# A change to a kernel

A Trainium2 kernel in raw Bass. Each change is traced through the code before it is run; then its result is given, and at the end why.

## The inputs

The reference program's inputs, by name, type and shape:

~~~text
x: float32 [8, 256, 256]
ctx_1024: float32 [8, 256, 256]
mask_BxS2_bk0: bool [8, 256]
mask_BxS2_ff1: float32 [8, 256]
g_xattn: float32 [2]
g_ffn: float32 [2]
L0_xattn_ln_x_w: float32 [256]
L0_xattn_ln_x_b: float32 [256]
L0_xattn_ln_l_w: float32 [256]
L0_xattn_ln_l_b: float32 [256]
L0_xattn_Wq: float32 [256, 512]
L0_xattn_Wkv: float32 [256, 1024]
L0_xattn_q_scale: float32 [64]
L0_xattn_k_scale: float32 [64]
L0_xattn_Wo: float32 [512, 256]
L0_xattn_ln_o_w: float32 [256]
L0_xattn_ln_o_b: float32 [256]
L0_ffn_Wq: float32 [256, 1024]
L0_ffn_bq: float32 [1024]
L0_ffn_Wk: float32 [256, 1024]
L0_ffn_bk: float32 [1024]
L0_ffn_Wv: float32 [256, 1024]
L0_ffn_bv: float32 [1024]
L0_ffn_Wr: float32 [256, 16]
L0_ffn_br: float32 [16]
L0_ffn_Wo: float32 [256, 256]
L0_ffn_bo: float32 [256]
L1_xattn_wq: float32 [256, 256]
L1_xattn_wk: float32 [256, 256]
L1_xattn_wv: float32 [256, 256]
L1_xattn_ln_gamma: float32 [256]
L1_xattn_ln_beta: float32 [256]
L1_xattn_dense_w: float32 [256, 256]
L1_xattn_dense_b: float32 [256]
L1_ffn_gate_w: float32 [256, 8]
L1_ffn_experts: float32 [8, 256, 256]
~~~

## The kernel

This version passes the check below. Parts that the changes do not touch are left out, as marked.

~~~python
from contextlib import ExitStack
import concourse.bass as bass
from concourse import mybir
F32 = mybir.dt.float32
F16 = mybir.dt.float16
I32 = mybir.dt.int32
U32 = mybir.dt.uint32
U8 = mybir.dt.uint8
ALU = mybir.AluOpType
ACT = mybir.ActivationFunctionType
AX = mybir.AxisListType.X
P = 128
B, S, D = 8, 256, 256
NT = S // P
ND = D // P
HA, DH = 8, 64
INNER = HA * DH
KV = 2 * S
KT = KV // P
UNITS = HA * NT
OFF = 1e30
NH_B, NA_B = 16, 4
ROW_B = 7 * DH + 2
BIAS_B = 11 * DH
HC, DC = 16, 16
HP_C = P // DC
E, M = 8, 32
SINKHORN = 8
class Chain:
    def __init__(self, eng, sem):
        self.eng, self.sem, self.base, self.n = eng, sem, 0, 0
    def step(self, ins):
        self.n += 1
        return ins.then_inc(self.sem, 1)
    def wait(self):
        if isinstance(self.base, int) and self.base + self.n <= 0:
            return
        self.eng.wait_ge(self.sem, self.base + self.n)
    def mark(self):
        self.per, self.n = self.n, 0
        return self.per
    def leave(self, base):
        self.base, self.n = 0, base
def need(eng, sem, value):
    if isinstance(value, int) and value <= 0:
        return
    eng.wait_ge(sem, value)
def build(nc, io, stages=4):
    with ExitStack() as ctx:
        def sb(name, shape, dt=F32):
            return ctx.enter_context(nc.sbuf_tensor(name, shape, dt))
        def sem(name):
            return ctx.enter_context(nc.semaphore(name))
        pe_, dve_, act_, pool_ = nc.tensor, nc.vector, nc.scalar, nc.gpsimd
        banks = [ctx.enter_context(nc.psum_tensor(f"bank{i}", [P, 512], F32)) for i in range(8)]
        def bank16(i):
            return banks[i][:, :].bitcast(F16)
        def heads(ap):
            return ap.rearrange("p (h d) -> p h d", d=DH)
        def across(ap, n):
            return ap.unsqueeze(2).broadcast_to([P, ap.shape[1], n])
# ... lines 62 to 80 left out
        ident = sb("ident", [P, P])
# ... lines 82 to 84 left out
        mask8 = sb("mask8", [P, B, S], U8)
        gates = sb("gates", [P, 4])
        wq_a = carve([P, ND, INNER], F32, h_flat, taken_h)
        wkv_a = carve([P, ND, 2 * INNER])
        wo_a = carve([P, INNER // P, D], F32, h_flat, taken_h)
# ... lines 90 to 96 left out
        xn_a = carve([P, KT, D])
        xT_a = carve([P, ND, KV])
# ... lines 99 to 107 left out
        mask_row = sb("mask_row", [P, KV])
# ... lines 109 to 114 left out
        o_a = carve([P, INNER], F32, h_flat, taken_h)
        oT_a = carve([P, INNER // P, P], F32, h_flat, taken_h)
        stat_o = sb("stat_o", [P, 6])
        mv_o = sb("mv_o", [P, 2])
        rstd_o = sb("rstd_o", [P, 2])
        y_a = carve([P, D], F32, h_flat, taken_h)
# ... lines 121 to 206 left out
        x_in = [sem(f"x_in{i}") for i in range(4)]
        c_in = [sem(f"c_in{i}") for i in range(4)]
        w_in = sem("w_in"); w2_in = sem("w2_in"); small_in = sem("small_in")
# ... lines 210 to 217 left out
        a_pT = [sem("a_pT_dve"), sem("a_pT_act")]; a_pv = sem("a_pv")
        a_on = sem("a_on"); a_oT_ps = sem("a_oT_ps"); a_oT = sem("a_oT"); a_wo_ps = sem("a_wo_ps")
# ... lines 220 to 292 left out
            def rstd(b):
                need(pool, c_var, b + 1)
                ch.step(pool_.tensor_tensor(rstd_c[:, 1, :], mv_c[:, :, 1], eps6[:, 0:6], ALU.add))
                ch.wait()
                ch.step(pool_.tensor_tensor(rstd_c[:, 0, :], rstd_c[:, 1, :], half[:, 0:6], ALU.pow))
                ch.wait()
                ch.step(pool_.tensor_tensor(rstd_c[:, 1, :], rstd_c[:, 0, :], mv_c[:, :, 0], ALU.mult))
                ch.wait()
                pool_.tensor_tensor(rstd_c[:, 1, :], rstd_c[:, 1, :], minus1[:, 0:6], ALU.mult).then_inc(c_rstd, 1)
# ... lines 302 to 306 left out
            def out_rstd(b):
                need(pool, c_yvar, b + 1)
                ch.step(pool_.tensor_tensor(rstd_y[:, 0, :], mv_y[:, :, 1], eps6[:, 0:NT], ALU.add))
                ch.wait()
                pool_.tensor_tensor(rstd_y[:, 1, :], rstd_y[:, 0, :], half[:, 0:NT], ALU.pow).then_inc(c_yrstd, 1)
            def residual(b):
                need(pool, c_yg, b + 1)
                ch.step(pool_.tensor_tensor(y_c[:, :, :], y_c[:, :, :],
                                            gated_rows[:, 1:2, :].broadcast_to([P, NT, D]), ALU.add))
                ch.wait()
                pool.sem_inc(held_pool, 1)
                xt = x_all[:, bass.ds(NT * b, NT), :]
                pool_.tensor_tensor(xt, xt, y_c[:, :, :], ALU.add).then_inc(c_x, 1)
# ... lines 320 to 342 left out
        def dve_late(dve, ch):
            def hold(semaphore, value):
                dve.wait_ge(semaphore, value)
                if not isinstance(value, int):
                    dve.sem_inc(held, 1)
# ... lines 348 to 383 left out
                def low(j):
                    need(dve, b_hi, NA_B * b + j + 1)
                    w, bank = head_w[:, par, j, :], banks[j % 2]
                    dve_.scalar_tensor_tensor(q_low[:, j, :], bank[:, 0:S], w[:, BIAS_B:BIAS_B + 1], q_high[:, j, :],
                                              ALU.add, ALU.subtract)
                    kl = k_both[DH:P, j, :]
                    dve_.scalar_tensor_tensor(kl, bank[DH:P, S:2 * S], w[DH:P, BIAS_B + 1:BIAS_B + 2], kl,
                                              ALU.add, ALU.subtract).then_inc(b_lo, 1)
                def maximum(j):
                    need(dve, b_s_ps, NA_B * b + j + 1)
                    dve_.tensor_reduce(negmax_b[:, j, :], banks[2 + j % 2][:, :].rearrange("p (t n) -> p t n", n=S),
                                       AX, ALU.max, negate=True).then_inc(b_max, 1)
                def copy_pT(j):
                    need(dve, b_pT_ps, NA_B * b + j + 1)
                    need(dve, b_pv, NA_B * b + j - 1)
                    dve_.tensor_copy(probsT[:, j % 2, :], banks[4 + j % 2][:, :]).then_inc(b_pT[0], 1)
# ... lines 400 to 437 left out
            def stats(b):
                need(dve, c_q_ps, b + 1)
                for t in range(NT):
                    ch.step(dve_.bn_stats(stat_c[:, t, :], banks[1][:, D * t:D * t + D]))
                need(dve, c_kv_ps, b + 1)
                for t in range(NT):
                    for w in range(2):
                        ch.step(dve_.bn_stats(stat_c[:, 2 + 2 * t + w, :], banks[2 + t][:, D * w:D * w + D]))
                hold(dve_steps, ch.base + ch.n)
                if not isinstance(b, int) or b:
                    hold(c_kvn, b)
                for i in range(6):
                    last = dve_.bn_aggr(mv_c[:, i, :], stat_c[:, i, :])
                last.then_inc(c_var, 1)
# ... lines 452 to 463 left out
            def own_queries(b):
                need(dve, c_relu, b + 1)
                dve_.tensor_scalar(qpT_c[:, :, :], qpT_c[:, :, :], 1e-6, None, ALU.add).then_inc(c_qp, 1)
                need(dve, c_qp, b + 1)
                need(dve, c_num_ps, b)
# ... lines 469 to 484 left out
            def own_sums(b):
# ... lines 486 to 495 left out
                last.then_inc(c_kvm, 1)
            def divide(b):
                need(dve, c_num_ps, b + 1)
                for dt in range(ND):
                    num = banks[6 + dt][:, 0:DC * (DC + 1)].rearrange("p (n e) -> p n e", e=DC + 1)
                    ch.step(dve_.tensor_scalar(den_c[:, dt, :], num[:, :, DC], 1e-6, None, ALU.add))
                ch.wait()
                ch.step(dve_.reciprocal(den_c[:, :, :], den_c[:, :, :]))
                ch.wait()
                need(dve, c_aT_ps, b)
                for dt in range(ND):
                    num = banks[6 + dt][:, 0:DC * (DC + 1)].rearrange("p (n e) -> p n e", e=DC + 1)
                    last = dve_.tensor_tensor(att_c[:, dt, :].rearrange("p (n e) -> p n e", e=DC), num[:, :, 0:DC],
                                              across(den_c[:, dt, :], DC), ALU.mult)
                last.then_inc(c_att, 1)
            def out_stats(b):
                need(dve, c_y_ps, b + 1)
                need(dve, c_x, b)
                ch.step(dve_.tensor_tensor(y_c[:, :, :], banks[5][:, :].rearrange("p (t n) -> p t n", n=D),
                                           norm_rows[:, 2:3, :].broadcast_to([P, NT, D]), ALU.add))
                ch.wait()
                for t in range(NT):
                    ch.step(dve_.bn_stats(stat_y[:, t, :], y_c[:, t, :]))
                hold(dve_steps, ch.base + ch.n)
                for t in range(NT):
                    last = dve_.bn_aggr(mv_y[:, t, :], stat_y[:, t, :])
                last.then_inc(c_yvar, 1)
            def out_norm(b):
                need(dve, c_yrstd, b + 1)
                for t in range(NT):
                    ch.step(dve_.tensor_scalar(y_c[:, t, :], y_c[:, t, :], mv_y[:, t, 0:1], rstd_y[:, 1, t:t + 1],
                                               ALU.subtract, ALU.mult))
                ch.wait()
                dve_.tensor_tensor(y_c[:, :, :], y_c[:, :, :], gated_rows[:, 0:1, :].broadcast_to([P, NT, D]),
                                   ALU.mult).then_inc(c_yg, 1)
            def turn(i, first=True, second=True, third=True):
                if second:
                    norm_q(i + 1)
# ... lines 534 to 630 left out
            for b in range(B):
                dve.wait_ge(e_o_ps, b + 1)
                xt = x_all[:, NT * b:NT * b + NT, :]
                dve_.scalar_tensor_tensor(xt, banks[2 + b % 2][:, :].rearrange("p (t n) -> p t n", n=D), gates[:, 3:4],
                                          xt, ALU.mult, ALU.add).then_inc(e_x, 1)
        def act_late(act):
            def copy_hT(n, sums):
# ... lines 638 to 644 left out
            def attend(b, par):
                def high(j):
                    need(act, b_qk_ps, NA_B * b + j + 1)
                    w, bank = head_w[:, par, j, :], banks[j % 2]
                    act_.activation(q_high[:, j, :], bank[:, 0:S], ACT.Identity, bias=w[:, BIAS_B:BIAS_B + 1])
                    act_.activation(k_both[:, j, :], bank[:, S:2 * S], ACT.Identity,
                                    bias=w[:, BIAS_B + 1:BIAS_B + 2]).then_inc(b_hi, 1)
                def exps(j):
                    need(act, b_max, NA_B * b + j + 1)
                    need(act, b_pT_ps, NA_B * b + j - 1)
                    for t in range(NT):
                        last = act_.activation(probs[:, j % 2, S * t:S * t + S], banks[2 + j % 2][:, S * t:S * t + S],
                                               ACT.Exp, bias=negmax_b[:, j, t:t + 1], scale=1.0,
                                               accum_out=rowsum_b[:, t, j:j + 1])
                    last.then_inc(b_ex, 1)
                def copy_pT(j):
                    need(act, b_pT_ps, NA_B * b + j + 1)
                    need(act, b_pv, NA_B * b + j - 1)
                    act_.activation(probsT[:, j % 2, :], banks[4 + j % 2][:, :], ACT.Copy).then_inc(b_pT[1], 1)
                high(0)
                high(1)
# ... lines 666 to 687 left out
            def copy_ctxT(b):
                need(act, c_cT_ps, b + 1)
                act_.activation(ctxT[:, :, :], banks[0][:, :].rearrange("p (k n) -> p k n", n=S), ACT.Copy)\
                    .then_inc(c_cT, 1)
# ... lines 692 to 713 left out
            def copy_attT(b):
                need(act, c_aT_ps, b + 1)
                act_.activation(attT_c[:, :, :], banks[5][:, :].rearrange("p (k n) -> p k n", n=S), ACT.Copy)\
                    .then_inc(c_aT, 1)
            def turn(i, first=True, second=True, third=True):
                if second:
                    norm_kv(i + 1)
# ... lines 721 to 737 left out
            for b in range(B):
                act.wait_ge(e_xg_ps, b + 1)
                act_.activation(xgT[:, :, :, b, :], banks[b % 2][:, :].rearrange("p (a e m) -> p a e m", a=ND, m=M),
                                ACT.Copy).then_inc(e_xg, 1)
            for e in range(1, E, 2):
                act.wait_ge(e_yT_ps, e + 1)
                act_.activation(yT[:, :, :, e, :], banks[4 + e % 4][:, :].rearrange("p (a b m) -> p a b m", a=ND, m=M),
                                ACT.Copy).then_inc(e_yT[1], 1)
            for b in range(B):
                act.wait_ge(e_y_ps, b + 1)
# ... lines 748 to 754 left out
        def pe_late(pe):
# ... lines 756 to 786 left out
                def scores_of(j):
                    need(pe, b_lo, NA_B * b + j + 1)
                    need(pe, b_ex, NA_B * b + j - 1)
                    for t in range(NT):
                        for v, q in enumerate((q_high, q_low)):
                            last = pe_.matmul(banks[2 + j % 2][:, S * t:S * t + S], q[:, j, P * t:P * t + P],
                                              k_both[:, j, :], start=v == 0, stop=v == 1)
                    last.then_inc(b_s_ps, 1)
                def transposes_p(j):
                    need(pe, b_ex, NA_B * b + j + 1)
                    need(pe, b_pT[j % 2], NA_B // 2 * b + j // 2)
                    for t in range(NT):
                        for k in range(NT):
                            last = pe_.transpose(banks[4 + j % 2][:, S * k + P * t:S * k + P * t + P],
                                                 probs[:, j % 2, S * t + P * k:S * t + P * k + P], ident[:, :])
                    last.then_inc(b_pT_ps, 1)
                def values(j):
                    need(pe, b_pT[j % 2], NA_B // 2 * b + j // 2 + 1)
                    if j == 0:
                        need(pe, b_v, b + 1)
                        need(pe, b_x, b)
                    for t in range(NT):
                        for k in range(NT):
                            at = D * t + DH * j
                            last = pe_.matmul(banks[7][:, at:at + DH],
                                              probsT[:, j % 2, S * k + P * t:S * k + P * t + P],
                                              v_b[:, k, DH * j:DH * j + DH], start=k == 0, stop=k == NT - 1)
                    last.then_inc(b_pv, 1)
# ... lines 815 to 860 left out
            def project(b, par):
                need(pe, c_cur, b + 1)
                for k in range(ND):
                    for t in range(NT):
                        last = pe_.transpose(banks[0][:, S * k + P * t:S * k + P * t + P],
                                             ctx_b[:, par, t, P * k:P * k + P], ident[:, :])
                last.then_inc(c_cT_ps, 1)
                for t in range(NT):
                    for k in range(ND):
                        last = pe_.matmul(banks[1][:, D * t:D * t + D], hT[:, par, k, P * t:P * t + P],
                                          w_c[:, 0, k, :], start=k == 0, stop=k == ND - 1)
                last.then_inc(c_q_ps, 1)
                need(pe, c_cT, b + 1)
                need(pe, c_kvn, b)
                for t in range(NT):
                    for k in range(ND):
                        last = pe_.matmul(banks[2 + t][:, :], ctxT[:, k, P * t:P * t + P], w_c[:, 1:3, k, :],
                                          start=k == 0, stop=k == ND - 1)
                last.then_inc(c_kv_ps, 1)
# ... lines 880 to 905 left out
            def transposes_att(b):
# ... lines 907 to 911 left out
                last.then_inc(c_aT_ps, 1)
            def out_project(b):
                need(pe, c_aT, b + 1)
                for t in range(NT):
                    for k in range(ND):
                        last = pe_.matmul(banks[5][:, D * t:D * t + D], attT_c[:, k, P * t:P * t + P],
                                          dense_c[:, k, :], start=k == 0, stop=k == ND - 1)
                last.then_inc(c_y_ps, 1)
            def turn(i, par, first=True, second=True, third=True):
                if third:
                    numerators(i)
# ... lines 923 to 1016 left out
        tok = "b (t p) d -> p (b t) d"
        rows = "(t p) n -> p t n"
        @block.sync
        def _(sp):
            x_v, c_v = io["x"].rearrange(tok, p=P), io["ctx_1024"].rearrange(tok, p=P)
            for i in range(4):
                sp.dma_start(c_all[:, 4 * i:4 * i + 4, :], c_v[:, 4 * i:4 * i + 4, :]).then_inc(c_in[i], 16)
                sp.dma_start(x_all[:, 4 * i:4 * i + 4, :], x_v[:, 4 * i:4 * i + 4, :]).then_inc(x_in[i], 16)
                if i == 0:
                    sp.dma_start(wkv_a[:, :, :], io["L0_xattn_Wkv"].rearrange(rows, p=P)).then_inc(w_in, 16)
                    sp.dma_start(wq_a[:, :, :], io["L0_xattn_Wq"].rearrange(rows, p=P)).then_inc(w_in, 16)
                if i == 1:
                    sp.dma_start(wo_a[:, :, :], io["L0_xattn_Wo"].rearrange(rows, p=P)).then_inc(w2_in, 16)
            sp.dma_start(head_tab[:, :, 0:6 * DH], io["head_weights"]).then_inc(b_in, 16)
            sp.dma_start(head_tab[:, :, 6 * DH:7 * DH],
                         io["L0_ffn_bv"].rearrange("(h d) -> h d", d=DH).unsqueeze(0).broadcast_to([P, NH_B, DH]))\
                .then_inc(b_in, 16)
            sp.dma_start(head_tab[:, :, 7 * DH:ROW_B], io["head_biases"]).then_inc(b_in, 16)
            sp.dma_start(w_router[:, :, :], io["L0_ffn_Wr"].rearrange(rows, p=P)).then_inc(b_in, 16)
            sp.dma_start(b_router[:, :], io["L0_ffn_br"].unsqueeze(0).broadcast_to([B, NH_B])).then_inc(b_in, 16)
            sp.dma_start(wo_b[:, :, :], io["L0_ffn_Wo"].rearrange(rows, p=P)).then_inc(b_in, 16)
            sp.dma_start(bo_b[:, :], io["L0_ffn_bo"].unsqueeze(0).broadcast_to([P, D])).then_inc(b_in, 16)
            for i, w in enumerate(("wq", "wk", "wv")):
                sp.dma_start(w_c[:, i, :, :], io[f"L1_xattn_{w}"].rearrange(rows, p=P)).then_inc(c_w_in, 16)
            sp.dma_start(dense_c[:, :, :], io["L1_xattn_dense_w"].rearrange(rows, p=P)).then_inc(c_w_in, 16)
            for i, w in enumerate(("ln_gamma", "ln_beta", "dense_b")):
                sp.dma_start(norm_rows[:, i, :], io[f"L1_xattn_{w}"].unsqueeze(0).broadcast_to([P, D]))\
                    .then_inc(c_w_in, 16)
            sp.dma_start(norm_cols[:, :, :], io["norm_cols"]).then_inc(c_w_in, 16)
            sp.dma_start(em[:, :], io["em"]).then_inc(c_w_in, 16)
            sp.dma_start(w_gate[:, :, :], io["L1_ffn_gate_w"].rearrange(rows, p=P)).then_inc(e_in, 16)
            sp.wait_ge(r_chosen, 1)
            sp.dma_start(chosen[0:1, :], chosen8[:, :]).then_inc(r_sent, 16)
            if stages > 3:
                sp.wait_ge(b_sel, B)
                sp.dma_start(w_exp[:, :, :, :], io["L1_ffn_experts"].rearrange("e (t p) n -> p e t n", p=P))\
                    .then_inc(e_in, 16)
            out_v = io["out"].rearrange(tok, p=P)
            if stages < 4:
                sp.wait_ge(*{1: (a_x, NT * B), 2: (b_x, B), 3: (c_x, B)}[stages])
                sp.dma_start(out_v, x_all[:, :, :]).then_inc(out_done, 16)
                sp.wait_ge(out_done, 16)
            else:
                for b in range(B):
                    sp.wait_ge(e_x, b + 1)
                    sp.dma_start(out_v[:, NT * b:NT * b + NT, :], x_all[:, NT * b:NT * b + NT, :]).then_inc(out_done, 16)
                sp.wait_ge(out_done, 16 * B)
        @block.gpsimd
        def _(pool):
# ... lines 1066 to 1093 left out
            ch.wait()
            pool_.tensor_copy(ident16[:, :], ident[:, :]).then_inc(ident_ready, 1)
            pool.wait_ge(small_in, SMALL * 16)
            pool.wait_ge(gates_ready, 1)
            ch.step(pool_.tensor_scalar(ln_o[:, :, :], ln_o[:, :, :], gates[:, 0:1], 1.0, ALU.mult, ALU.mult))
            start = ch.n
            def rstd(b):
                need(pool, a_var, b + 1)
                need(pool, a_xn, b)
                ch.step(pool_.tensor_tensor(tiny_a[:, 0, :], mv_a[:, :, 1], eps5[:, 0:KT], ALU.add))
                ch.wait()
                ch.step(pool_.tensor_tensor(rstd_a[:, :], tiny_a[:, 0, :], half[:, 0:KT], ALU.pow))
                ch.wait()
                lat, t = rstd_a[:, NT:KT], tiny_a[:, 1, NT:KT]
                ch.step(pool_.tensor_tensor(t, lat, lat, ALU.mult))
                ch.wait()
                ch.step(pool_.tensor_tensor(t, t, mv_a[:, NT:KT, 1], ALU.mult))
                ch.wait()
                ch.step(pool_.tensor_tensor(t, t, eps5[:, 0:NT], ALU.add))
                ch.wait()
                ch.step(pool_.tensor_tensor(t, t, half[:, 0:NT], ALU.pow))
                ch.wait()
                pool_.tensor_tensor(lat, lat, t, ALU.mult).then_inc(a_rstd, 1)
            def norms(b, i):
                need(pool, a_ss, 6 * b + i + 1)
                pool_.tensor_tensor(rnorm[:, i, :], sumsq[:, i, :], half[:, 0:HA], ALU.pow).then_inc(a_rn, 1)
            def low(b, i):
                need(pool, a_hi, 6 * b + i + 1)
                dst = kk16[:, i, :, :] if i < KT else qq16[:, i - KT, :, :]
                pool_.tensor_tensor(dst[:, :, DH:2 * DH], heads(normed[:, i % 2, :]), dst[:, :, 0:DH],
                                    ALU.subtract).then_inc(a_lo, 1)
            def out_rstd(b, qt):
                need(pool, a_ovar, NT * b + qt + 1)
                ch.step(pool_.tensor_tensor(rstd_o[:, 0:1], mv_o[:, 1:2], eps5[:, 0:1], ALU.add))
                ch.wait()
                pool_.tensor_tensor(rstd_o[:, 1:2], rstd_o[:, 0:1], half[:, 0:1], ALU.pow).then_inc(a_orstd, 1)
            def residual(b, qt):
                need(pool, a_y, NT * b + qt + 1)
                ch.step(pool_.tensor_tensor(y_a[:, :], y_a[:, :], ln_o[:, 0, :], ALU.mult))
                ch.wait()
                ch.step(pool_.tensor_tensor(y_a[:, :], y_a[:, :], ln_o[:, 1, :], ALU.add))
                ch.wait()
                pool.sem_inc(held_pool, 1)
                xt = x_all[:, NT * b + qt, :]
                pool_.tensor_tensor(xt, xt, y_a[:, :], ALU.add).then_inc(a_x, 1)
            def batch(b):
                rstd(b)
                for i in range(KT + NT + 1):
                    if i < KT + NT:
                        norms(b, i)
                    if i:
                        low(b, i - 1)
                for qt in range(NT):
                    out_rstd(b, qt)
                    residual(b, qt)
            ch.n = start
            batch(0)
            per = ch.n - start
            with pool.Fori(1, B) as b:
                ch.base, ch.n = start + per * b, 0
                batch(b)
            ch.leave(start + per * B)
            if stages > 1:
                pool_late(pool, ch)
        @block.vector
        def _(dve):
            ch = Chain(dve, dve_steps)
            ch.step(dve_.memset(mask_row[:, :], 0.0))
            dve.wait_ge(small_in, SMALL * 16)
            ch.step(dve_.tensor_tensor(qk_scale[:, 0, :], qk_scale[:, 0, :], qk_scale[:, 1, :], ALU.mult))
            start = ch.n
            def hold(semaphore, value):
                if isinstance(value, int) and value <= 0:
                    return
                dve.wait_ge(semaphore, value)
                if not isinstance(value, int):
                    dve.sem_inc(held, 1)
            def token_tile(b, t):
                return c_all[:, NT * b + t, :] if t < NT else x_all[:, NT * b + t - NT, :]
            def stats(b):
                for t in range(KT):
                    ch.step(dve_.bn_stats(stat_a[:, t, :], token_tile(b, t)))
                hold(dve_steps, ch.base + ch.n)
                hold(a_xn, b)
                for t in range(KT):
                    last = dve_.bn_aggr(mv_a[:, t, :], stat_a[:, t, :])
                last.then_inc(a_var, 1)
            def norm(b):
                need(dve, a_rstd, b + 1)
                need(dve, a_xT_ps, ND * b)
                for t in range(KT):
                    last = dve_.tensor_scalar(xn_a[:, t, :], token_tile(b, t), mv_a[:, t, 0:1], rstd_a[:, t:t + 1],
                                              ALU.subtract, ALU.mult)
                last.then_inc(a_xn, 1)
            def head_sums(b, i):
                need(dve, a_sq, 6 * b + i + 1)
                ch.step(dve_.tensor_reduce(sumsq[:, i, :], heads(square[:, i % 2, :]), AX, ALU.add))
                ch.wait()
                dve_.tensor_scalar(sumsq[:, i, :], sumsq[:, i, :], 1e-24, None, ALU.max).then_inc(a_ss, 1)
            def unit_norm(b, i):
                need(dve, a_rn, 6 * b + i + 1)
                need(dve, a_lo, 6 * b + i - 1)
                n = heads(normed[:, i % 2, :])
                ins = dve_.tensor_tensor(n, heads(banks[i][:, :]), across(rnorm[:, i, :], DH), ALU.mult)
                if i >= KT:
                    ch.step(ins)
                    ch.wait()
                    ins = dve_.tensor_tensor(n, n, qk_scale[:, 0:1, :].broadcast_to([P, HA, DH]), ALU.mult)
                ins.then_inc(a_kn, 1)
            def transposed(b, j):
                need(dve, a_kqT_ps, 8 * b + j + 1)
                if j < KT:
                    dst, src = kT16[:, :, P * j:P * j + P], j
                else:
                    qt, v = divmod(j - KT, 2)
                    dst, src = qT16[:, v, :, P * qt:P * qt + P], (4 + v if qt == 0 else v)
                dve_.tensor_copy(dst, bank16(src).rearrange("p (h n) -> p h n", h=HA)).then_inc(a_kqT, 1)
            def maximum(b, u):
                need(dve, a_ex, UNITS * b + u - 1)
                hold(a_s_ps, UNITS * b + u + 1)
                dve_.tensor_tensor_reduce(out=scores[:, u % 2, :], in0=banks[2 + u % 2][:, :], in1=mask_row[:, :],
                                          scale=-8.0, scalar=3e38, op0=ALU.add, op1=ALU.min,
                                          accum_out=negmax[:, u:u + 1]).then_inc(a_max, 1)
            def copy_pT(b, u):
                need(dve, a_pT_ps, UNITS * b + u + 1)
                need(dve, a_pv, UNITS * b + u - 1)
                dve_.tensor_copy(probsT[:, u % 2, :], banks[4 + u % 2][:, :]).then_inc(a_pT[0], 1)
            def divide(b, qt):
                need(dve, a_pv, UNITS * b + HA * (qt + 1))
                ch.step(dve_.reciprocal(recip_a[:, :], rowsum[:, HA * qt:HA * qt + HA]))
                ch.wait()
                need(dve, a_oT_ps, NT * b + qt)
                dve_.tensor_tensor(heads(o_a[:, :]), heads(banks[6 + qt][:, :]), across(recip_a[:, :], DH),
                                   ALU.mult).then_inc(a_on, 1)
            def out_stats(b, qt):
                need(dve, a_wo_ps, NT * b + qt + 1)
                ch.step(dve_.bn_stats(stat_o[:, :], banks[1][:, 0:D]))
                hold(dve_steps, ch.base + ch.n)
                dve_.bn_aggr(mv_o[:, :], stat_o[:, :]).then_inc(a_ovar, 1)
            def out_norm(b, qt):
                need(dve, a_orstd, NT * b + qt + 1)
                need(dve, a_x, NT * b + qt)
                dve_.tensor_scalar(y_a[:, :], banks[1][:, 0:D], mv_o[:, 0:1], rstd_o[:, 1:2], ALU.subtract,
                                   ALU.mult).then_inc(a_y, 1)
            def batch(b):
                stats(b)
                norm(b)
                ch.step(dve_.tensor_scalar(mask_row[:, 0:S], mask8[:, b, :], OFF, -OFF, ALU.mult, ALU.add))
                n = KT + NT
                for i in range(n + 1):
                    if i < n:
                        head_sums(b, i)
                    if i:
                        unit_norm(b, i - 1)
                    if i > 2:
                        transposed(b, i - 3)
                for j in range(n - 2, 8):
                    transposed(b, j)
                hold(dve_steps, ch.base + ch.n)
                maximum(b, 0)
                maximum(b, 1)
                for u in range(UNITS):
                    if u + 2 < UNITS:
                        maximum(b, u + 2)
                    if u % 2 == 0:
                        copy_pT(b, u)
                    if u == HA:
                        divide(b, 0)
                    if u == HA + 4:
                        out_stats(b, 0)
                    if u == HA + 5:
                        out_norm(b, 0)
                divide(b, 1)
                out_stats(b, 1)
                out_norm(b, 1)
            for i in range(4):
                dve.wait_ge(c_in[i], 16)
                dve.wait_ge(x_in[i], 16)
            batch(0)
            per = ch.n - start
            with dve.Fori(1, B) as b:
                ch.base, ch.n = start + per * b, 0
                batch(b)
            ch.leave(start + per * B)
            if stages > 1:
                dve_late(dve, ch)
        @block.scalar
        def _(act):
            def row(ap):
                return ap.unsqueeze(0).broadcast_to([P, ap.shape[0]])
            pre = "L0_xattn_"
            small = [(ln_cols[:, :, :], io["ln_cols"]),
                     (gates[:, 0:2], row(io["g_xattn"])), (gates[:, 2:4], row(io["g_ffn"])),
# ... lines 1287 to 1291 left out
                act.dma_start(dst, src).then_inc(small_in, 16)
            act.wait_ge(small_in, SMALL * 16)
            act_.activation(gates[:, :], gates[:, :], ACT.Tanh).then_inc(gates_ready, 1)
            def copy_xT(b):
                for dt in range(ND):
                    need(act, a_xT_ps, ND * b + dt + 1)
                    for part in range(2):
                        w, c = ln_cols[:, 2 * part, dt:dt + 1], ln_cols[:, 2 * part + 1, dt:dt + 1]
                        cut = slice(S * part, S * part + S)
                        last = act_.activation(xT_a[:, dt, cut], banks[6 + dt][:, cut], ACT.Identity, bias=c, scale=w)
                    last.then_inc(a_xT, 1)
            def squares(b, i):
                need(act, a_kq_ps, 6 * b + i + 1)
                need(act, a_ss, 6 * b + i - 1)
                act_.activation(square[:, i % 2, :], banks[i][:, :], ACT.Square).then_inc(a_sq, 1)
            def high(b, i):
                need(act, a_kn, 6 * b + i + 1)
                n = heads(normed[:, i % 2, :])
                if i < KT:
                    act_.activation(kk16[:, i, :, 0:DH], n, ACT.Copy).then_inc(a_hi, 1)
                else:
                    q = qq16[:, i - KT, :, :]
                    act_.activation(q[:, :, 0:DH], n, ACT.Copy)
                    act_.activation(q[:, :, 2 * DH:3 * DH], n, ACT.Copy).then_inc(a_hi, 1)
            def copy_v(b, t):
                need(act, a_v_ps, KT * b + t + 1)
                act_.activation(v_a[:, t, :], banks[6 + t % 2][:, :], ACT.Copy).then_inc(a_v, 1)
            def exps(b, u):
                need(act, a_max, UNITS * b + u + 1)
                need(act, a_pT_ps, UNITS * b + u - 1)
                act_.activation(probs[:, u % 2, :], scores[:, u % 2, :], ACT.Exp, bias=negmax[:, u:u + 1], scale=-1.0,
                                accum_out=rowsum[:, u:u + 1]).then_inc(a_ex, 1)
            def copy_pT(b, u):
                need(act, a_pT_ps, UNITS * b + u + 1)
                need(act, a_pv, UNITS * b + u - 1)
                act_.activation(probsT[:, u % 2, :], banks[4 + u % 2][:, :], ACT.Copy).then_inc(a_pT[1], 1)
            def copy_oT(b, qt):
                need(act, a_oT_ps, NT * b + qt + 1)
                need(act, a_wo_ps, NT * b + qt)
                act_.activation(oT_a[:, :, :], banks[0][:, :].rearrange("p (k n) -> p k n", n=P), ACT.Copy)\
                    .then_inc(a_oT, 1)
            def batch(b):
                copy_xT(b)
                n = KT + NT
                for i in range(n + 2):
                    if i < n:
                        squares(b, i)
                    if i > 1:
                        high(b, i - 2)
                for t in range(KT):
                    copy_v(b, t)
                exps(b, 0)
                for u in range(UNITS):
                    if u + 1 < UNITS:
                        exps(b, u + 1)
                    if u % 2:
                        copy_pT(b, u)
                    if u == HA + 2:
                        copy_oT(b, 0)
                copy_oT(b, 1)
            batch(0)
            with act.Fori(1, B) as b:
                batch(b)
            if stages > 1:
                act_late(act)
        @block.tensor
        def _(pe):
            def transposes_x(b):
                need(pe, a_xn, b + 1)
                need(pe, a_on, NT * b)
                for dt in range(ND):
                    for t in range(KT):
                        last = pe_.transpose(banks[6 + dt][:, P * t:P * t + P], xn_a[:, t, P * dt:P * dt + P],
                                             ident[:, :])
                    last.then_inc(a_xT_ps, 1)
            def project(bank, t, w, done):
                for k in range(ND):
                    last = pe_.matmul(banks[bank][:, :], xT_a[:, k, P * t:P * t + P], w[:, k, :], start=k == 0,
                                      stop=k == ND - 1)
                last.then_inc(done, 1)
            def project_kq(b, i):
                if i == 0:
                    need(pe, a_xT, ND * b + ND)
                    need(pe, a_oT, NT * b)
                    need(pe, a_y, NT * b)
                if i == 2:
                    need(pe, a_max, UNITS * b)
                if i == 4:
                    need(pe, a_pT[0], UNITS // 2 * b)
                    need(pe, a_pT[1], UNITS // 2 * b)
                if i < KT:
                    project(i, i, wkv_a[:, :, 0:INNER], a_kq_ps)
                else:
                    project(i, i - KT + NT, wq_a, a_kq_ps)
            def project_v(b, t):
                need(pe, a_v, KT * b + t - 1)
                project(6 + t % 2, t, wkv_a[:, :, INNER:], a_v_ps)
            def transposes_kq(b, j):
                if j < KT:
                    need(pe, a_lo, 6 * b + j + 1)
                    dst, src = bank16(j), kk16[:, j, :, :]
                else:
                    qt, v = divmod(j - KT, 2)
                    need(pe, a_lo, 6 * b + KT + qt + 1)
                    if j == KT + 1:
                        need(pe, a_kn, 6 * b + KT + NT)
                    if qt == 1:
                        need(pe, a_kqT, 8 * b + v + 1)
                    dst, src = bank16(4 + v if qt == 0 else v), qq16[:, qt, :, DH * v:DH * v + 2 * DH]
                for h in range(HA):
                    last = pe_.transpose(dst[:, P * h:P * h + P], src[:, h, :], ident16[:, :])
                last.then_inc(a_kqT_ps, 1)
            def scores_of(b, u):
                qt, h = divmod(u, HA)
                if u == 0:
                    need(pe, a_kqT, 8 * b + KT + 2)
                if u == HA:
                    need(pe, a_kqT, 8 * b + 8)
                if u >= 2:
                    need(pe, a_max, UNITS * b + u - 1)
                for v in range(2):
                    last = pe_.matmul(banks[2 + u % 2][:, :], qT16[:, v, h, P * qt:P * qt + P], kT16[:, h, :],
                                      start=v == 0, stop=v == 1)
                last.then_inc(a_s_ps, 1)
            def transposes_p(b, u):
                need(pe, a_ex, UNITS * b + u + 1)
                if u >= 2:
                    need(pe, a_pT[u % 2], UNITS // 2 * b + u // 2)
                for kt in range(KT):
                    last = pe_.transpose(banks[4 + u % 2][:, P * kt:P * kt + P], probs[:, u % 2, P * kt:P * kt + P],
                                         ident[:, :])
                last.then_inc(a_pT_ps, 1)
            def values(b, u):
                qt, h = divmod(u, HA)
                need(pe, a_pT[u % 2], UNITS // 2 * b + u // 2 + 1)
                if u == 0:
                    need(pe, a_v, KT * b + KT)
                for kt in range(KT):
                    last = pe_.matmul(banks[6 + qt][:, DH * h:DH * h + DH], probsT[:, u % 2, P * kt:P * kt + P],
                                      v_a[:, kt, DH * h:DH * h + DH], start=kt == 0, stop=kt == KT - 1)
                last.then_inc(a_pv, 1)
            def transposes_o(b, qt):
                need(pe, a_on, NT * b + qt + 1)
                for k in range(INNER // P):
                    last = pe_.transpose(banks[0][:, P * k:P * k + P], o_a[:, P * k:P * k + P], ident[:, :])
                last.then_inc(a_oT_ps, 1)
            def out_project(b, qt):
                need(pe, a_oT, NT * b + qt + 1)
                need(pe, a_y, NT * b + qt)
                for k in range(INNER // P):
                    last = pe_.matmul(banks[1][:, 0:D], oT_a[:, k, :], wo_a[:, k, :], start=k == 0,
                                      stop=k == INNER // P - 1)
                last.then_inc(a_wo_ps, 1)
            def batch(b):
                transposes_x(b)
                for i in range(KT + NT):
                    project_kq(b, i)
                project_v(b, 0)
                project_v(b, 1)
                for j in range(KT):
                    transposes_kq(b, j)
                project_v(b, 2)
                project_v(b, 3)
                for j in range(KT, 8):
                    transposes_kq(b, j)
                scores_of(b, 0)
                scores_of(b, 1)
                for u in range(UNITS):
                    if u + 2 < UNITS:
                        scores_of(b, u + 2)
                    transposes_p(b, u)
                    if u:
                        values(b, u - 1)
                    if u == HA + 1:
                        transposes_o(b, 0)
                    if u == HA + 3:
                        out_project(b, 0)
                values(b, UNITS - 1)
                transposes_o(b, 1)
                out_project(b, 1)
            pe.wait_ge(ident_ready, 1)
            pe.wait_ge(w_in, 32)
            pe.wait_ge(w2_in, 16)
            batch(0)
            with pe.Fori(1, B) as b:
                batch(b)
            if stages > 1:
                pe_late(pe)
SMALL = 8
def kernel(**inputs):
    import numpy as np
    import concourse.bacc as bacc
    from concourse.bass_utils import run_bass_kernel_spmd as run
    nc = bacc.Bacc("TRN2", target_bir_lowering=False, num_devices=1)
    arrays, io = {}, {}
    laid = {name: np.asarray(value) for name, value in inputs.items()}
# ... lines 1488 to 1495 left out
    for name, value in laid.items():
        a = np.ascontiguousarray(value)
        arrays[f"in_{name}"] = a
        io[name] = nc.dram_tensor(f"in_{name}", a.shape, mybir.dt.from_np(a.dtype), kind="ExternalInput").ap()
    io["out"] = nc.dram_tensor("out_0", (B, S, D), F32, kind="ExternalOutput").ap()
# ... lines 1501 to 1503 left out
~~~

## The check

Each version is built for the chip and then run in the instruction-level simulator with its race detector on. The run must end, and the outputs must be finite and agree with the reference within bounds. A version can fail by a data race, a semaphore race, a deadlock, NaN or inf, wrong values, a read of memory that it has not written, or a refusal by the build. The simulator fills memory that was never written with NaN and refuses most reads of bytes that still belong to an earlier tile. The race detector takes semaphore waits and drains, with what follows from them, as order. Queue order serves between TensorE's matmuls and transposes, except in the row-tile case below; on another engine it does not order a compute instruction's write after an earlier compute instruction's read, whatever the distance. It also counts as data races, when nothing orders them, two engines on one PSUM bank and 32-partition quadrant, reads included; two matmuls from different row tiles of one tiling mode into one bank and quadrant; and two Pool instructions in which different Q7 cores both read or both write the same 16 partitions, the cores being counted from each operand's start partition. A wait on an engine's compute instruction covers its earlier compute instructions. Most reads of SBUF or PSUM bytes last written under another tensor's name are refused, padding included.

## Change 1, to the kernel above

~~~diff
--- before.py
+++ after.py
@@ -1023,8 +1023,10 @@
                 sp.dma_start(c_all[:, 4 * i:4 * i + 4, :], c_v[:, 4 * i:4 * i + 4, :]).then_inc(c_in[i], 16)
                 sp.dma_start(x_all[:, 4 * i:4 * i + 4, :], x_v[:, 4 * i:4 * i + 4, :]).then_inc(x_in[i], 16)
                 if i == 0:
-                    sp.dma_start(wkv_a[:, :, :], io["L0_xattn_Wkv"].rearrange(rows, p=P)).then_inc(w_in, 16)
+                    wkv = io["L0_xattn_Wkv"].rearrange(rows, p=P)
+                    sp.dma_start(wkv_a[:, :, 0:INNER], wkv[:, :, 0:INNER]).then_inc(w_in, 16)
                     sp.dma_start(wq_a[:, :, :], io["L0_xattn_Wq"].rearrange(rows, p=P)).then_inc(w_in, 16)
+                    sp.dma_start(wkv_a[:, :, INNER:], wkv[:, :, INNER:]).then_inc(w_in, 16)
                 if i == 1:
                     sp.dma_start(wo_a[:, :, :], io["L0_xattn_Wo"].rearrange(rows, p=P)).then_inc(w2_in, 16)
             sp.dma_start(head_tab[:, :, 0:6 * DH], io["head_weights"]).then_inc(b_in, 16)
@@ -1136,23 +1138,31 @@
                 pool.sem_inc(held_pool, 1)
                 xt = x_all[:, NT * b + qt, :]
                 pool_.tensor_tensor(xt, xt, y_a[:, :], ALU.add).then_inc(a_x, 1)
-            def batch(b):
-                rstd(b)
+            def batch(b, first=False, last=False):
                 for i in range(KT + NT + 1):
                     if i < KT + NT:
                         norms(b, i)
                     if i:
                         low(b, i - 1)
-                for qt in range(NT):
-                    out_rstd(b, qt)
-                    residual(b, qt)
-            ch.n = start
-            batch(0)
-            per = ch.n - start
-            with pool.Fori(1, B) as b:
-                ch.base, ch.n = start + per * b, 0
+                    if i == 2 and not first:
+                        out_rstd(b - 1, 1)
+                if not first:
+                    residual(b - 1, 1)
+                if not last:
+                    rstd(b + 1)
+                out_rstd(b, 0)
+                residual(b, 0)
+            rstd(0)
+            batch(0, first=True)
+            fore, per = ch.n, 12
+            with pool.Fori(1, B - 1) as b:
+                ch.base, ch.n = fore + per * (b - 1), 0
                 batch(b)
-            ch.leave(start + per * B)
+                assert ch.n == per
+            ch.leave(fore + per * (B - 2))
+            batch(B - 1, last=True)
+            out_rstd(B - 1, 1)
+            residual(B - 1, 1)
             if stages > 1:
                 pool_late(pool, ch)
         @block.vector
@@ -1227,28 +1237,33 @@
                                    ALU.mult).then_inc(a_on, 1)
             def out_stats(b, qt):
                 need(dve, a_wo_ps, NT * b + qt + 1)
-                ch.step(dve_.bn_stats(stat_o[:, :], banks[1][:, 0:D]))
+                ch.step(dve_.bn_stats(stat_o[:, :], banks[1 + 4 * qt][:, 0:D]))
                 hold(dve_steps, ch.base + ch.n)
                 dve_.bn_aggr(mv_o[:, :], stat_o[:, :]).then_inc(a_ovar, 1)
             def out_norm(b, qt):
                 need(dve, a_orstd, NT * b + qt + 1)
                 need(dve, a_x, NT * b + qt)
-                dve_.tensor_scalar(y_a[:, :], banks[1][:, 0:D], mv_o[:, 0:1], rstd_o[:, 1:2], ALU.subtract,
+                dve_.tensor_scalar(y_a[:, :], banks[1 + 4 * qt][:, 0:D], mv_o[:, 0:1], rstd_o[:, 1:2], ALU.subtract,
                                    ALU.mult).then_inc(a_y, 1)
-            def batch(b):
-                stats(b)
-                norm(b)
-                ch.step(dve_.tensor_scalar(mask_row[:, 0:S], mask8[:, b, :], OFF, -OFF, ALU.mult, ALU.add))
+            def batch(b, first=False, last=False):
+                if not first:
+                    divide(b - 1, 1)
                 n = KT + NT
                 for i in range(n + 1):
                     if i < n:
                         head_sums(b, i)
                     if i:
                         unit_norm(b, i - 1)
-                    if i > 2:
-                        transposed(b, i - 3)
-                for j in range(n - 2, 8):
-                    transposed(b, j)
+                    if i == 2 and not first:
+                        out_stats(b - 1, 1)
+                    if i == 3 and not first:
+                        out_norm(b - 1, 1)
+                    if i > n - 2:
+                        transposed(b, 2 * (i - n) + 2)
+                        transposed(b, 2 * (i - n) + 3)
+                ch.step(dve_.tensor_scalar(mask_row[:, 0:S], mask8[:, b, :], OFF, -OFF, ALU.mult, ALU.add))
+                transposed(b, KT)
+                transposed(b, KT + 1)
                 hold(dve_steps, ch.base + ch.n)
                 maximum(b, 0)
                 maximum(b, 1)
@@ -1257,24 +1272,37 @@
                         maximum(b, u + 2)
                     if u % 2 == 0:
                         copy_pT(b, u)
+                    if u == 1:
+                        transposed(b, KT + 2)
+                        transposed(b, KT + 3)
+                    if u == 2 and not last:
+                        stats(b + 1)
+                    if u == HA - 2 and not last:
+                        norm(b + 1)
                     if u == HA:
                         divide(b, 0)
                     if u == HA + 4:
                         out_stats(b, 0)
                     if u == HA + 5:
                         out_norm(b, 0)
-                divide(b, 1)
-                out_stats(b, 1)
-                out_norm(b, 1)
-            for i in range(4):
+            dve.wait_ge(c_in[0], 16)
+            dve.wait_ge(x_in[0], 16)
+            stats(0)
+            norm(0)
+            for i in range(1, 4):
                 dve.wait_ge(c_in[i], 16)
                 dve.wait_ge(x_in[i], 16)
-            batch(0)
-            per = ch.n - start
-            with dve.Fori(1, B) as b:
-                ch.base, ch.n = start + per * b, 0
+            batch(0, first=True)
+            fore, per = ch.n, 17
+            with dve.Fori(1, B - 1) as b:
+                ch.base, ch.n = fore + per * (b - 1), 0
                 batch(b)
-            ch.leave(start + per * B)
+                assert ch.n == per, ch.n
+            ch.leave(fore + per * (B - 2))
+            batch(B - 1, last=True)
+            divide(B - 1, 1)
+            out_stats(B - 1, 1)
+            out_norm(B - 1, 1)
             if stages > 1:
                 dve_late(dve, ch)
         @block.scalar
@@ -1298,7 +1326,7 @@
                     for part in range(2):
                         w, c = ln_cols[:, 2 * part, dt:dt + 1], ln_cols[:, 2 * part + 1, dt:dt + 1]
                         cut = slice(S * part, S * part + S)
-                        last = act_.activation(xT_a[:, dt, cut], banks[6 + dt][:, cut], ACT.Identity, bias=c, scale=w)
+                        last = act_.activation(xT_a[:, dt, cut], banks[dt][:, cut], ACT.Identity, bias=c, scale=w)
                     last.then_inc(a_xT, 1)
             def squares(b, i):
                 need(act, a_kq_ps, 6 * b + i + 1)
@@ -1328,18 +1356,20 @@
             def copy_oT(b, qt):
                 need(act, a_oT_ps, NT * b + qt + 1)
                 need(act, a_wo_ps, NT * b + qt)
-                act_.activation(oT_a[:, :, :], banks[0][:, :].rearrange("p (k n) -> p k n", n=P), ACT.Copy)\
+                act_.activation(oT_a[:, :, :], banks[4 * qt][:, :].rearrange("p (k n) -> p k n", n=P), ACT.Copy)\
                     .then_inc(a_oT, 1)
-            def batch(b):
-                copy_xT(b)
+            def batch(b, first=False, last=False):
                 n = KT + NT
                 for i in range(n + 2):
                     if i < n:
                         squares(b, i)
+                    if i == 1 and not first:
+                        copy_oT(b - 1, 1)
                     if i > 1:
                         high(b, i - 2)
-                for t in range(KT):
-                    copy_v(b, t)
+                    if i >= n - 1:
+                        copy_v(b, i - n + 1)
+                copy_v(b, KT - 1)
                 exps(b, 0)
                 for u in range(UNITS):
                     if u + 1 < UNITS:
@@ -1348,20 +1378,25 @@
                         copy_pT(b, u)
                     if u == HA + 2:
                         copy_oT(b, 0)
-                copy_oT(b, 1)
-            batch(0)
-            with act.Fori(1, B) as b:
+                if not last:
+                    copy_xT(b + 1)
+            copy_xT(0)
+            batch(0, first=True)
+            with act.Fori(1, B - 1) as b:
                 batch(b)
+            batch(B - 1, last=True)
+            copy_oT(B - 1, 1)
             if stages > 1:
                 act_late(act)
         @block.tensor
         def _(pe):
             def transposes_x(b):
                 need(pe, a_xn, b + 1)
-                need(pe, a_on, NT * b)
+                need(pe, a_oT, NT * (b - 1) + 1)
+                need(pe, a_y, NT * (b - 1) + 1)
                 for dt in range(ND):
                     for t in range(KT):
-                        last = pe_.transpose(banks[6 + dt][:, P * t:P * t + P], xn_a[:, t, P * dt:P * dt + P],
+                        last = pe_.transpose(banks[dt][:, P * t:P * t + P], xn_a[:, t, P * dt:P * dt + P],
                                              ident[:, :])
                     last.then_inc(a_xT_ps, 1)
             def project(bank, t, w, done):
@@ -1372,13 +1407,12 @@
             def project_kq(b, i):
                 if i == 0:
                     need(pe, a_xT, ND * b + ND)
-                    need(pe, a_oT, NT * b)
-                    need(pe, a_y, NT * b)
                 if i == 2:
                     need(pe, a_max, UNITS * b)
                 if i == 4:
-                    need(pe, a_pT[0], UNITS // 2 * b)
-                    need(pe, a_pT[1], UNITS // 2 * b)
+                    need(pe, a_oT, NT * b)
+                if i == 5:
+                    need(pe, a_y, NT * b)
                 if i < KT:
                     project(i, i, wkv_a[:, :, 0:INNER], a_kq_ps)
                 else:
@@ -1433,48 +1467,61 @@
             def transposes_o(b, qt):
                 need(pe, a_on, NT * b + qt + 1)
                 for k in range(INNER // P):
-                    last = pe_.transpose(banks[0][:, P * k:P * k + P], o_a[:, P * k:P * k + P], ident[:, :])
+                    last = pe_.transpose(banks[4 * qt][:, P * k:P * k + P], o_a[:, P * k:P * k + P], ident[:, :])
                 last.then_inc(a_oT_ps, 1)
             def out_project(b, qt):
                 need(pe, a_oT, NT * b + qt + 1)
                 need(pe, a_y, NT * b + qt)
                 for k in range(INNER // P):
-                    last = pe_.matmul(banks[1][:, 0:D], oT_a[:, k, :], wo_a[:, k, :], start=k == 0,
+                    last = pe_.matmul(banks[1 + 4 * qt][:, 0:D], oT_a[:, k, :], wo_a[:, k, :], start=k == 0,
                                       stop=k == INNER // P - 1)
                 last.then_inc(a_wo_ps, 1)
-            def batch(b):
-                transposes_x(b)
+            def batch(b, first=False, last=False):
                 for i in range(KT + NT):
                     project_kq(b, i)
+                    if i == 0 and not first:
+                        transposes_o(b - 1, 1)
+                    if i == 1 and not first:
+                        out_project(b - 1, 1)
                 project_v(b, 0)
                 project_v(b, 1)
-                for j in range(KT):
-                    transposes_kq(b, j)
+                transposes_kq(b, 0)
+                transposes_kq(b, 1)
                 project_v(b, 2)
+                transposes_kq(b, 2)
+                transposes_kq(b, 3)
                 project_v(b, 3)
-                for j in range(KT, 8):
-                    transposes_kq(b, j)
+                transposes_kq(b, KT)
+                transposes_kq(b, KT + 1)
                 scores_of(b, 0)
                 scores_of(b, 1)
                 for u in range(UNITS):
                     if u + 2 < UNITS:
                         scores_of(b, u + 2)
                     transposes_p(b, u)
+                    if u == 1:
+                        transposes_kq(b, KT + 2)
+                        transposes_kq(b, KT + 3)
                     if u:
                         values(b, u - 1)
                     if u == HA + 1:
                         transposes_o(b, 0)
                     if u == HA + 3:
+                        if first:
+                            pe.wait_ge(w2_in, 16)
                         out_project(b, 0)
+                    if u == UNITS - 2 and not last:
+                        transposes_x(b + 1)
                 values(b, UNITS - 1)
-                transposes_o(b, 1)
-                out_project(b, 1)
             pe.wait_ge(ident_ready, 1)
-            pe.wait_ge(w_in, 32)
-            pe.wait_ge(w2_in, 16)
-            batch(0)
-            with pe.Fori(1, B) as b:
+            transposes_x(0)
+            pe.wait_ge(w_in, 16 * 3)
+            batch(0, first=True)
+            with pe.Fori(1, B - 1) as b:
                 batch(b)
+            batch(B - 1, last=True)
+            transposes_o(B - 1, 1)
+            out_project(B - 1, 1)
             if stages > 1:
                 pe_late(pe)
 SMALL = 8
~~~

### Trace

1. The hunks in order.
- sync: `wkv_a` is loaded in two column halves with `wq_a` between them, so `w_in` reaches 48.
- Pool: `batch` defers `out_rstd` and `residual` of (b-1,1), `rstd(b+1)` moves inside, and the step constants are `fore` and 12.
- Vector: (b-1,1) output work moves into batch b on bank 5. `transposed` is regrouped, and `mask_row` is written later. `stats(b+1)` is at u=2, `norm(b+1)` at u=6, and the period is 17.
- Scalar: `copy_xT` reads banks 0/1 at the batch end. `copy_oT` reads bank 0 or 4, and `copy_v` is interleaved.
- Tensor: `transposes_x` uses banks 0/1 with new waits. `transposes_o(.,1)` uses bank 4 and `out_project(.,1)` bank 5. `transposes_kq` 6 and 7 move to u=1, the `w2_in` wait moves, and waits in `project_kq` change.

2. Weights. Three DMAs add 16 each, and `pe.wait_ge(w_in, 16 * 3)` asks for the full sum, so no partial count can meet it. `[:, :, 0:INNER]` and `[:, :, INNER:]` cover all 1024 columns. `wo_a` is first read in `out_project(0,0)`, directly behind `pe.wait_ge(w2_in, 16)`. Both close.

3. Step counts, Vector. Middle trip: `divide(b-1,1)` 1, `head_sums` 6, `unit_norm` for i=4,5 gives 2, `out_stats` 1, mask 1, `stats(b+1)` 4, `divide(b,0)` 1, `out_stats(b,0)` 1. The sum is 17, as asserted. Pool: 1 + 2 + 6 + 1 + 2 = 12. The loops run b=1..6, six trips, and `leave(fore + per * (B - 2))` adds six. At b=1 the base is `fore`. The bases are right.

4. Is `transposes_x(b+1)` safe on banks 0/1 at u=14? Bank 0 held `transposes_kq(6)`, read by `transposed(b,6)`, then `transposes_o(b,0)`, read by `copy_oT(b,0)`. Bank 1 held kq 7, then `out_project(b,0)`, read by `out_norm(b,0)`. The waits are `a_oT >= 2b+1` and `a_y >= 2b+1`, which cover both last readers; `a_y` also covers the earlier Vector reads. For b+1=0 the value is -1 and nothing has been used. `project_kq(b,0)` then waits `a_xT >= 2b+2`, freeing both banks.

5. Can that wait deadlock? PE at u=14 needs `out_norm(b,0)` from Vector u=13. Vector u=13 first runs `maximum(15)`, needing `a_s_ps` 16, issued by PE at u=13, and `a_ex` 14, given at Scalar trip 12. `out_norm` needs Pool `out_rstd(b,0)`, needing `out_stats` at Vector u=12, needing `out_project(b,0)` at PE u=11. That needs Scalar `copy_oT` at trip 10, PE `transposes_o` at u=9, and Vector `divide` at u=8 with `a_pv` 16b+8, from `values(7)` at PE u=8. `a_xn >= b+2` needs `norm(b+1)` at u=6, after Pool `rstd(b+1)`, whose input `stats(b+1)` is at Vector u=2. Every edge points backwards.

6. Banks 4/5 for the deferred half. `transposes_o(b-1,1)` writes bank 4, last read by `copy_pT(b-1,14)`; PE already waited for that in `values(14)`. Bank 5's reader, Scalar `copy_pT(15)`, is covered by `values(15)`. The removed `a_pT` waits are thus implied. `project_kq(b,4)` waits `a_oT >= 2b`, and i=5 waits `a_y >= 2b`, so bank 4's `copy_oT` and bank 5's `out_norm` are finished.

7. Head of batch, cycle check. PE: kq0, `transposes_o` (needs Vector's opening `divide(b-1,1)`, `a_pv` 16b), kq1, `out_project` (needs `copy_oT` behind `squares(b,1)`, which needs kq1, already issued). Vector i=2 runs `unit_norm(1)`, then `out_stats`. Pool runs norms(2), needing `head_sums(2)`, and low(1), needing high(1). Scalar gives high(1) after squares(3), which needs PE kq3 and `a_ss` 6b+2. Both are available. Then Pool runs `out_rstd(b-1,1)`. Vector i=3 `unit_norm(2)` needs norms(2) and low(0), both ahead of it. `out_norm` gives `a_y` 2b before PE needs it at i=5. No cycle.

8. Banks 6/7. The old `a_on` wait left `transposes_x`. `project_v(b,0)` and `project_v(b,1)` now overwrite them after `transposes_o(b-1,1)`, which waited `a_on >= 2b`, so both divides have read. It closes.

9. Regrouped transposes. At i=5 Vector takes 0,1; at i=6 it takes 2,3; then 4,5; 6,7 at u=1. PE issues in the same order. `project_v(2)` needs `copy_v(0)` at Scalar i=5 behind high(3), hence `unit_norm(3)` at Vector i=4. `project_v(3)` needs `copy_v(1)` behind high(4), hence `unit_norm(4)`, before any `transposed`. At u=0, `a_kqT >= 8b+6` covers banks 2 to 5. Kq 6,7 land in banks 0,1 behind `a_kqT >= 8b+v+1`. Queries of tile 1 are first read at `scores_of(8)`, behind 8b+8.

10. SBUF reuse.
- `mask_row` is rewritten after `divide(b-1,1)` waited `a_pv` 16b, which follows `maximum(b-1,15)`. Its readers follow `hold(dve_steps, ...)`.
- `mv_a` is rewritten behind `hold(a_xn, b+1)`, and `xn_a` behind `a_xT_ps >= 2(b+1)`.
- `rowsum` columns 8..15 are read by the deferred divide before `maximum(b,8)` can release `exps(b,8)`.
- `o_a` waits on `a_oT_ps` and `oT_a` on `a_wo_ps`. `y_a` waits on `a_x`: 2b-1 for the deferred one and 2b for (b,0), whose residual comes earlier on Pool.
- `mv_o` is rewritten by `bn_aggr` after waiting for a `bn_stats` later than the last `out_norm`.
- `xT_a` is rewritten after `a_xT_ps`, later on PE than all projections of b.

11. First and last trips. `stats(0)` reads tiles 0,1 of `c_all` and `x_all`, inside the DMAs awaited by `c_in[0]` and `x_in[0]`. The rest is awaited before `stats(1)`. In the loop b+1 reaches 7, so tile 15 is the last. Batch 7 skips the prefetch, and the tails run `divide`, `transposes_o`, `copy_oT`, `out_project` and `out_norm` in a satisfiable order.

12. Hand-over to the late stages. Banks 4/5 rather than 0/1 are the last busy ones. The opening of `pe_late` and the `carve` aliasing are left out; nothing printed shows an early writer, and Vector and Scalar still issue their final reads before their late code.

13. The riskiest access is `transposes_x(b+1)` into banks 0/1 during the units, closed by `need(pe, a_oT, NT * (b - 1) + 1)` with `need(pe, a_y, NT * (b - 1) + 1)`. No fault was found, so the forecast is that the version should pass, with the unseen stage entry as the remaining doubt.

Verdict before the run: it passes the check (chance of passing: 87 in 100).

### Result

The version passed the check.

## Why change 1 passed

A near version deadlocked:

~~~text
DeadlockException: Deadlock detected!
simulate(): machine quiescent with 16 timeline(s) still parked — deadlock:
  Core 0: PE waits for DVE, DVE waits for PE.
  The program has branches, so an instruction said to be still to come may never run.
  Core 0: PE is stuck at I-3934 (Matmult, kernel.py:1403): a_y (Sem148) is 1 and must be >= 2. DVE I-1345 (TensorScalarPtr, kernel.py:1246) would add 1, but comes 2 instructions after I-1342, where DVE is stuck; 4 more instructions would add to it.
[cut]
~~~

From that version to this one:

~~~diff
--- before.py
+++ after.py
@@ -1255,10 +1255,11 @@
                     if i:
                         unit_norm(b, i - 1)
-                    if i > 2:
-                        transposed(b, i - 3)
                     if i == 2 and not first:
                         out_stats(b - 1, 1)
                     if i == 3 and not first:
                         out_norm(b - 1, 1)
+                    if i > n - 2:
+                        transposed(b, 2 * (i - n) + 2)
+                        transposed(b, 2 * (i - n) + 3)
                 ch.step(dve_.tensor_scalar(mask_row[:, 0:S], mask8[:, b, :], OFF, -OFF, ALU.mult, ALU.add))
                 transposed(b, KT)
~~~

The change could most easily have broken at the head of batch b, where deferred output work shares Vector's in-order queue with the transposes. `project_kq(b, 5)` writes bank 5 and first waits `need(pe, a_y, NT * b)`. The last of those increments comes from `out_norm(b - 1, 1)` on Vector. PE issues `transposes_kq(b, 0)` only after that projection and the first two `project_v` calls.

The near version ran `transposed(b, i - 3)` under `if i > 2:`, ahead of `out_norm` in trip i = 3. With b = 1, Vector waited for `a_kqT_ps` 9 before `out_norm(0, 1)`, while PE waited for `a_y` 2 before producing it. The message shows `a_y` at 1 with 2 needed, and the instruction that would add 1 two instructions past Vector's stop. That the stop is `transposed(1, 0)` is likely, since the message names no semaphore there.

Here `if i > n - 2:` holds the first `transposed` back to i = 5, after `out_norm` at i = 3. `out_norm`'s other inputs need no transposed heads: Pool's `out_rstd(b - 1, 1)` follows norms 0 to 2 and lows 0 and 1, and `out_project(b - 1, 1)` follows only projections 0 and 1 and `transposes_o(b - 1, 1)` in PE's batch b. The deciding rule comes from the code: a wait must not stand on its queue ahead of the work its producer needs. The message confirms it.

The trace in hindsight. The forecast was right. Step 7 decided it: it followed PE, Scalar, Pool and Vector to `out_norm` and found `a_y` at 2b before PE needs it at i=5. It did not mention `transposed` there; step 9 supplied the placement, "At i=5 Vector takes 0,1". Recounting gives 17 Vector steps and 12 Pool steps, six loop trips, and tile 15 as the last prefetched. Step 12 rested on left-out lines, the opening of `pe_late` and the `carve` layout. The pass settles that doubt for the simulator; a run on a chip was not run.

To carry over. When output work of one batch is deferred into the head of the next, list for each engine every wait that stands ahead of the deferred instruction. Then check that none of their producers sits behind a wait on that instruction's own increment.
